# A change to a kernel

A Trainium2 kernel in raw Bass. Each change is traced through the code before it is run; then its result is given, and at the end why.

## The inputs

From the reference program:

~~~python
kernel_name = 'mk_adaln_ffn_d1_seqx_r8_603a12'
~~~

The reference program's inputs, by name, type and shape:

~~~text
x: float32 [128, 32, 512]
cond_128: float32 [128, 128]
L0_cond_W0: float32 [128, 128]
L0_cond_b0: float32 [128]
L0_cond_W1: float32 [128, 128]
L0_cond_b1: float32 [128]
L0_cond_W2: float32 [128, 8]
L0_cond_b2: float32 [8]
L0_cond_weight: float32 [8, 32, 32, 1]
L0_cond_bias_k: float32 [8, 32]
L0_ffn_w_gate: float32 [1376, 512]
L0_ffn_w_up: float32 [1376, 512]
L0_ffn_w_down: float32 [512, 1376]
~~~

## The kernel

This version passes the check below.

~~~python
import concourse.bass as bass
from concourse import mybir
from contextlib import ExitStack
P = 128
GROUP = 32
B, C, D = 128, 32, 512
BT = P // C
TILES = B // BT
K = 8
OQ = P // (BT * K)
F = 1376
FG = F // GROUP
SLICES = [16, 16, 11]
OFF = [0, 512, 1024]
DG = D // GROUP
DC = D // P
FC = (F + P - 1) // P
FP = FC * P
ROWS = (F + P - 1) // P
LAST = F - (ROWS - 1) * P
EXP16 = 0x7F80
MIN16 = 27 << 7
BIAS16 = 7 << 7
QMAX = 240.0
def adaln_mx_ffn(nc, x, cond, W0, b0, W1, b1, W2, b2, cw, cb, wg, wu, wd, out):
    f32, bf16, f8 = mybir.dt.float32, mybir.dt.bfloat16, mybir.dt.float8e4
    i32, i16 = mybir.dt.int32, mybir.dt.int16
    ALU, ACT, AX = mybir.AluOpType, mybir.ActivationFunctionType, mybir.AxisListType
    x_rows = x.rearrange("(t b) c d -> (b c) t d", b=BT)
    out_rows = out.rearrange("(t b) c d -> (b c) t d", b=BT)
    with ExitStack() as ctx:
        def sb(name, shape, dt):
            return ctx.enter_context(nc.sbuf_tensor(name, shape, dt))
        def pb(name, shape, dt):
            return ctx.enter_context(nc.psum_tensor(name, shape, dt))
        def sem(name):
            return ctx.enter_context(nc.semaphore(name))
        X = sb("X", [P, TILES * D], f32)
        wgT = sb("wgT", [P, DC, F], bf16)
        wuT = sb("wuT", [P, DC, F], bf16)
        wdT = sb("wdT", [P, FC, D], bf16)
        RING = 6
        wnat = sb("wnat", [P, RING, 2, D], f32)
        dnat = sb("dnat", [P, DC, F], f32)
        wq8 = sb("wq8", [P, F], f8)
        wq16 = sb("wq16", [P, F], bf16)
        wd16 = sb("wd16", [P, FP], bf16)
        wmax = sb("wmax", [P, FG], f32)
        wexp = sb("wexp", [P, FG], i16)
        wsc = sb("wsc", [P, 3, FG], bf16)
        winv = sb("winv", [P, FG], f32)
        identf = sb("identf", [P, P], f32)
        ident = sb("ident", [P, P], bf16)
        bdmask = sb("bdmask", [P, BT, C], f32)
        pick_t = sb("pick_t", [P, TILES], f32)
        pick_b = sb("pick_b", [P, BT], f32)
        condn = sb("condn", [P, P], f32)
        condT = sb("condT", [P, P], f32)
        w0s = sb("w0s", [P, P], f32)
        w1s = sb("w1s", [P, P], f32)
        w2s = sb("w2s", [P, K], f32)
        b0c = sb("b0c", [P, 1], f32)
        b1c = sb("b1c", [P, 1], f32)
        b2r = sb("b2r", [P, K], f32)
        h0T = sb("h0T", [P, P], f32)
        h1T = sb("h1T", [P, P], f32)
        logit = sb("logit", [P, K], f32)
        lmax = sb("lmax", [P, 1], f32)
        eatt = sb("eatt", [P, K], f32)
        esum = sb("esum", [P, 1], f32)
        erec = sb("erec", [P, 1], f32)
        att = sb("att", [P, K], f32)
        attm = sb("attm", [P, OQ, BT, K], f32)
        attR = sb("attR", [P, OQ, TILES], f32)
        cwbd = sb("cwbd", [P, C // OQ, P], f32)
        cbbd = sb("cbbd", [BT * K, P], f32)
        aggT = sb("aggT", [P, TILES, C], f32)
        abias = sb("abias", [P, TILES], f32)
        bd = sb("bd", [P, BT, C], f32)
        c32 = sb("c32", [P, D], f32)
        xmax = sb("xmax", [P, DG], f32)
        xexp = sb("xexp", [P, DG], i16)
        xsc = sb("xsc", [P, DG], bf16)
        xinv = sb("xinv", [P, DG], f32)
        xq8 = sb("xq8", [P, D], f8)
        xq16 = sb("xq16", [P, D], bf16)
        xd16 = sb("xd16", [P, D], bf16)
        xT = sb("xT", [P, 2, DC, P], bf16)
        h32 = sb("h32", [P, 2, F], f32)
        hmax = sb("hmax", [P, FG], f32)
        hexp = sb("hexp", [P, FG], i16)
        hsc = sb("hsc", [P, 2, FG], bf16)
        hinv = sb("hinv", [P, FG], f32)
        hq8 = sb("hq8", [P, F], f8)
        hq16 = sb("hq16", [P, F], bf16)
        hd16 = sb("hd16", [P, FP], bf16)
        hT = sb("hT", [P, 2, FC, P], bf16)
        yo = sb("yo", [P, 2, D], f32)
        G = [pb(f"G{n}", [P, 512], f32) for n in range(2)]
        U = [pb(f"U{n}", [P, 512], f32) for n in range(2)]
        Y = pb("Y", [P, 512], f32)
        CP = pb("CP", [P, 512], f32)
        TA = pb("TA", [P, 1024], bf16)
        GB = G[0][:, :].bitcast(bf16)
        AGG, AGG_AT = 2, 5
        x_first, x_second, x_rest = sem("x_first"), sem("x_second"), sem("x_rest")
        cond_in, cwb_in = sem("cond_in"), sem("cwb_in")
        mlp_in = [sem(f"mlp_in{n}") for n in range(3)]
        w_in = [sem(f"w_in{n}") for n in range(RING)]
        d_in = [sem(f"d_in{n}") for n in range(4)]
        pool_c = sem("pool_c")
        logit_r = sem("logit_r")
        dve_c = sem("dve_c")
        act_c = sem("act_c")
        pe_c = sem("pe_c")
        wmax_r, wexp_r, wsc_r, winv_r = sem("wmax_r"), sem("wexp_r"), sem("wsc_r"), sem("winv_r")
        wa_r, wconv_r, wclamp_r, wq_r, wt_r, wt_out = (sem(n) for n in (
            "wa_r", "wconv_r", "wclamp_r", "wq_r", "wt_r", "wt_out"))
        wdt_r = sem("wdt_r")
        gu_r = sem("gu_r")
        silu_r = sem("silu_r")
        mul_r = sem("mul_r")
        hmax_r = sem("hmax_r")
        hexp_r, hsc_r, hinv_r = sem("hexp_r"), sem("hsc_r"), sem("hinv_r")
        ha_r = sem("ha_r")
        hconv_r, hclamp_r = sem("hconv_r"), sem("hclamp_r")
        hq_r = sem("hq_r")
        ht_r = sem("ht_r")
        y_r, y_out, yo_r = sem("y_r"), sem("y_out"), sem("yo_r")
        bd_r, c_r, c_out = sem("bd_r"), sem("c_r"), sem("c_out")
        xmax_r, xexp_r, xsc_r, xinv_r = sem("xmax_r"), sem("xexp_r"), sem("xsc_r"), sem("xinv_r")
        xa_r, xconv_r, xclamp_r, xq_r = sem("xa_r"), sem("xconv_r"), sem("xclamp_r"), sem("xq_r")
        xt_r = sem("xt_r")
        hclamp_go, xclamp_go, hconv_go, xconv_go, sp_go = (sem(n) for n in (
            "hclamp_go", "xclamp_go", "hconv_go", "xconv_go", "sp_go"))
        stored = [sem(f"stored{n}") for n in range(2)]
        block = ctx.enter_context(nc.Block())
        def gj(ap, g):
            return ap.rearrange("p (g j) -> p g j", g=g)
        def jg(ap, g):
            return ap.rearrange("p (j g) -> p g j", g=g)
        def per_group(ap, g):
            return ap.unsqueeze(2).broadcast_to([P, g, GROUP])
        def wide(ap):
            return ap[:, 0:1024].rearrange("p (s j g) -> p s j g", s=2, g=16)
        def wide_scale(ap):
            return ap[:, 0:32].rearrange("p (s g) -> p s g", s=2).unsqueeze(2).broadcast_to([P, 2, GROUP, 16])
        def tail(ap):
            return ap[:, 1024:F].rearrange("p (j g) -> p j g", g=SLICES[2])
        def tail_scale(ap):
            return ap[:, 32:FG].unsqueeze(1).broadcast_to([P, GROUP, SLICES[2]])
        def wide_groups(ap):
            return ap[:, 0:1024].rearrange("p (s j g) -> p s g j", s=2, g=16)
        def wide_natural(ap):
            return ap[:, 0:1024].rearrange("p (s g j) -> p s g j", s=2, g=16)
        def upper(ap):
            return ap.bitcast(i16).rearrange("p (n two) -> p n two", two=2)[:, :, 1]
        def pairs(n):
            return n + max(0, n - ROWS)
        class At:
            def __init__(self, base, reg=None):
                self.base, self.reg, self.par = base, reg, base % 2
            def lin(self, k, c):
                v = k * self.base + c
                return v if self.reg is None else self.reg * (2 * k) + v
            def has(self, d):
                return self.reg is not None or 0 <= self.base + d < TILES
        def wait(eng, s, at, k, c):
            if at.reg is not None or k * at.base + c > 0:
                eng.wait_ge(s, at.lin(k, c))
        def pass_waits(eng, s):
            eng.sem_inc(s, 1)
        START = (0, 1, 2, "logits", 3, "softmax", 4, "spread", 5, 6, 7, "aggregate", At(-3), 8)
        MIDDLE = START + (9, At(-2), 10, At(-1), 11, 12)
        SP_ORDER = MIDDLE + (13, 14, At(0), 15, At(1), 16, At(2))
        PE_ORDER = MIDDLE + (At(0), At(1), At(2))
        ACT_ORDER = MIDDLE + ("convert 12", "convert 13", At(0), "convert 14", At(1), At(2))
        POOL_ORDER = MIDDLE + (13, 14, At(0), At(1), At(2))
        DVE_ORDER = START + (9, At(-2), 10, "round -2", At(-1), 11, "round -1", 12, 13, 14, At(0), 15, At(1), 16,
                             At(2))
        def prologue(weights, events, step, order):
            events["mlp"]()
            for item in order:
                if isinstance(item, str) and item in events:
                    events[item]()
                elif isinstance(item, int):
                    weights(item)
                elif isinstance(item, At):
                    step(item)
        nothing = {name: lambda: None for name in ("mlp", "logits", "softmax", "spread", "aggregate")}
        def run(eng, step):
            step(At(3))
            with eng.Fori(0, (TILES - 8) // 2) as r:
                for u in range(2):
                    step(At(4 + u, r))
            for i in range(TILES - 4, TILES + 3):
                step(At(i))
        def scales(dve, mx, ex, sc, inv, mx_r, mx_n, ex_r, sc_r, inv_r, used_r, used_n, at, k):
            def exponent():
                wait(dve, mx_r, at, *mx_n)
                dve.tensor_scalar(ex, upper(mx), EXP16, None, ALU.bitwise_and).then_inc(ex_r, 1)
            def scale():
                wait(dve, ex_r, at, 1, k)
                dve.tensor_scalar(sc.bitcast(i16), ex, float(MIN16), float(-BIAS16), ALU.max, ALU.add).then_inc(sc_r, 1)
            def inverse():
                wait(dve, sc_r, at, 1, k)
                wait(dve, used_r, at, *used_n)
                dve.tensor_scalar(inv.bitcast(i32), sc.bitcast(i16), -65536.0, float(254 << 23),
                                  ALU.mult, ALU.add).then_inc(inv_r, 1)
            return exponent, scale, inverse
        @block.sync
        def _(sp):
            def load_rows(r):
                n = P if r < ROWS - 1 else LAST
                if r >= RING:
                    sp.wait_ge(wclamp_r, r - RING + 1)
                for m, w in enumerate((wg, wu)):
                    sp.dma_start(wnat[0:n, r % RING, m, :], w[r * P:r * P + n, :]).then_inc(w_in[r % RING], 16)
            def load_experts(bl):
                for q in range(OQ):
                    r = (q * BT + bl) * K
                    sp.dma_start(cwbd[r:r + K, :, C * bl:C * bl + C],
                                 cw[:, q * C // OQ:(q + 1) * C // OQ, :]).then_inc(cwb_in, 16)
                sp.dma_start(cbbd[K * bl:K * bl + K, C * bl:C * bl + C], cb).then_inc(cwb_in, 16)
            load_rows(0)
            sp.dma_start(w1s[:, :], W1).then_inc(mlp_in[1], 16)
            sp.dma_start(b1c[:, :], b1.rearrange("(p a) -> p a", a=1)).then_inc(mlp_in[1], 16)
            load_rows(1)
            sp.dma_start(w2s[:, :], W2).then_inc(mlp_in[2], 16)
            sp.dma_start(b2r[:, :], b2.rearrange("(a k) -> a k", a=1).broadcast_to([P, K])).then_inc(mlp_in[2], 16)
            for r in range(2, RING):
                load_rows(r)
            sp.wait_ge(pool_c, 8)
            for bl in range(BT):
                load_experts(bl)
                if bl == BT - 2:
                    load_rows(RING)
            sp.dma_start(X[:, 0:4 * D].rearrange("p (t d) -> p t d", d=D), x_rows[:, 0:4, :]).then_inc(x_first, 16)
            for r in range(RING + 1, ROWS):
                load_rows(r)
            for n in range(DC):
                sp.dma_start(dnat[:, n, :], wd[n * P:(n + 1) * P, :]).then_inc(d_in[n], 16)
            for n in range(4, TILES, 4):
                sp.dma_start(X[:, n * D:(n + 4) * D].rearrange("p (t d) -> p t d", d=D),
                             x_rows[:, n:n + 4, :]).then_inc(x_second if n == 4 else x_rest, 16)
            def weights(n):
                if n - 2 >= ROWS:
                    sp.wait_ge(wq_r, pairs(n - 1))
                    c = (n - 2 - ROWS) * P
                    sp.dma_start_transpose(wdT[:, :, c:c + P], wd16[:, :]).then_inc(wdt_r, 16)
            def step(at):
                if at.has(1):
                    slot = (at.par + 1) % 2
                    wait(sp, xq_r, at, 1, 2)
                    pass_waits(sp, sp_go)
                    wait(sp, gu_r, at, 3, 0)
                    pass_waits(sp, sp_go)
                    sp.dma_start_transpose(xT[:, slot, :, :], xd16[:, :]).then_inc(xt_r, 16)
                if at.has(-1):
                    slot = (at.par + 1) % 2
                    if at.base == 1:
                        sp.wait_ge(pool_c, 14)
                    wait(sp, hq_r, at, 2, 0)
                    pass_waits(sp, sp_go)
                    wait(sp, y_r, at, 1, -2)
                    pass_waits(sp, sp_go)
                    sp.dma_start_transpose(hT[:, slot, :, :], hd16[:, :]).then_inc(ht_r, 16)
                if at.has(-3):
                    wait(sp, yo_r, at, 1, -2)
                    slot = (at.par + 1) % 2
                    sp.dma_start(out_rows[:, bass.ds(at.lin(1, -3), 1), :],
                                 yo[:, slot:slot + 1, :]).then_inc(stored[slot], 16)
            prologue(weights, nothing, step, SP_ORDER)
            run(sp, step)
            for n in range(2):
                sp.wait_ge(stored[n], 16 * (TILES // 2 + 1))
        @block.gpsimd
        def _(pool):
            pool.memset(wd16[:, F:FP], 0.0).then_inc(pool_c, 1)
            pool.memset(identf[:, :], 0.0).then_inc(pool_c, 1)
            pool.memset(ident[:, :], 0.0).then_inc(pool_c, 1)
            pool.wait_ge(pool_c, 3)
            pool.affine_select(out=identf[:, :], in_=identf[:, :], compare_op=ALU.not_equal, fill=1.0,
                               base=0, pattern=[[-1, P]], channel_multiplier=1).then_inc(pool_c, 1)
            pool.affine_select(out=ident[:, :], in_=ident[:, :], compare_op=ALU.not_equal, fill=1.0,
                               base=0, pattern=[[-1, P]], channel_multiplier=1).then_inc(pool_c, 1)
            pool.memset(cwbd[:, :, :], 0.0).then_inc(pool_c, 1)
            pool.memset(attR[:, :, :], 0.0).then_inc(pool_c, 1)
            pool.memset(cbbd[:, :], 0.0).then_inc(pool_c, 1)
            pool.memset(bdmask[:, :, :], 0.0).then_inc(pool_c, 1)
            pool.wait_ge(pool_c, 9)
            for bl in range(BT):
                pool.memset(bdmask[C * bl:C * bl + C, bl, :], 1.0).then_inc(pool_c, 1)
                pool.wait_ge(pool_c, 10 + bl)
            pool.memset(hd16[:, F:FP], 0.0).then_inc(pool_c, 1)
            def weights(n):
                if n >= ROWS + 4:
                    return
                pool.wait_ge(winv_r, n + 1)
                if n < ROWS:
                    v, g = wnat[:, n % RING, :, :].rearrange("p m (g j) -> p (m g) j", j=GROUP), 2 * DG
                else:
                    v, g = gj(dnat[:, n - ROWS, :], FG), FG
                pool.tensor_tensor(v, v, per_group(winv[:, 0:g], g), ALU.mult).then_inc(wa_r, 1)
            def step(at):
                if at.has(3):
                    if at.base == -3:
                        pool.wait_ge(dve_c, 11 + OQ)
                        pool.wait_ge(pool_c, 13)
                    wait(pool, c_r, at, 1, 3)
                    pool.tensor_tensor(bd[:, :, :], aggT[:, bass.ds(at.lin(1, 3), 1), :].broadcast_to([P, BT, C]),
                                       bdmask[:, :, :], ALU.mult).then_inc(bd_r, 1)
                if at.has(-1):
                    wait(pool, hinv_r, at, 1, 0)
                    h = h32[:, (at.par + 1) % 2, :]
                    pool.tensor_tensor(wide(h), wide(h), wide_scale(hinv[:, :]), ALU.mult).then_inc(ha_r, 1)
                    pool.tensor_tensor(tail(h), tail(h), tail_scale(hinv[:, :]), ALU.mult).then_inc(ha_r, 1)
                if at.has(2):
                    wait(pool, xinv_r, at, 1, 3)
                    v = gj(c32[:, :], DG)
                    pool.tensor_tensor(v, v, per_group(xinv[:, :], DG), ALU.mult).then_inc(xa_r, 1)
                if at.has(-3):
                    wait(pool, y_out, at, 1, -2)
                    slot = (at.par + 1) % 2
                    pool.tensor_tensor(yo[:, slot, :], yo[:, slot, :], X[:, bass.ds(at.lin(D, -3 * D), D)],
                                       ALU.add).then_inc(yo_r, 1)
            prologue(weights, nothing, step, POOL_ORDER)
            run(pool, step)
        @block.scalar
        def _(act):
            act.dma_start(condn[:, :], cond).then_inc(cond_in, 16)
            act.dma_start(w0s[:, :], W0).then_inc(mlp_in[0], 16)
            act.dma_start(b0c[:, :], b0.rearrange("(p a) -> p a", a=1)).then_inc(mlp_in[0], 16)
            def mlp():
                act.wait_ge(pe_c, 2)
                act.activation(h0T[:, :], Y[:, 0:P], ACT.Gelu, bias=b0c[:, 0:1]).then_inc(act_c, 1)
                act.wait_ge(pe_c, 3)
                act.activation(h1T[:, :], Y[:, 0:P], ACT.Gelu, bias=b1c[:, 0:1]).then_inc(act_c, 1)
            def logits():
                act.wait_ge(dve_c, 5)
                act.activation(eatt[:, :], logit[:, :], ACT.Exp, accum_out=esum[:, 0:1]).then_inc(act_c, 1)
            def convert(n):
                width = 2 * D if n < ROWS else F
                act.wait_ge(wclamp_r, pairs(n + 1))
                if n:
                    act.wait_ge(wq_r, pairs(n))
                act.activation(wq16[:, 0:width], wq8[:, 0:width], ACT.Copy).then_inc(wconv_r, 1)
            def weights(n):
                if n >= 1:
                    convert(n - 1)
                if n >= 2:
                    rows_out(n - 2)
            def rows_out(r):
                s = min(r // 4, 2)
                g, g0 = SLICES[s], 4 * r - OFF[s] // GROUP
                ng = min(4, g - g0)
                for m, (bank, wT) in enumerate(((TA, wgT), (GB, wuT))):
                    act.wait_ge(wt_r, 2 * r + m + 1)
                    dst = wT[:, :, OFF[s]:OFF[s] + g * GROUP].rearrange("p k (j g) -> p k g j", g=g)
                    act.activation(dst[:, :, g0:g0 + ng, :],
                                   bank[:, 0:DC * P].rearrange("p (k g j) -> p k g j", k=DC, g=4)[:, :, 0:ng, :],
                                   ACT.Copy).then_inc(wt_out, 1)
            def silu(at, s):
                wait(act, gu_r, at, 3, s + 1)
                wait(act, hclamp_r, at, 1, -1)
                o, w = OFF[s], SLICES[s] * GROUP
                act.activation(h32[:, at.par, o:o + w], G[(at.par + s) % 2][:, 0:w], ACT.Silu).then_inc(silu_r, 1)
            def step(at):
                if at.has(0):
                    silu(at, 0)
                if at.has(-3):
                    wait(act, y_r, at, 1, -2)
                    slot = (at.par + 1) % 2
                    n = 16 * ((at.base - 3) // 2 + 1)
                    act.wait_ge(stored[slot], n if at.reg is None else at.reg * 16 + n)
                    act.activation(yo[:, slot, :], Y[:, :], ACT.Copy).then_inc(y_out, 1)
                if at.has(0):
                    silu(at, 1)
                    silu(at, 2)
                if at.has(-1):
                    wait(act, hclamp_r, at, 1, 0)
                    wait(act, hq_r, at, 2, -2)
                    pass_waits(act, hconv_go)
                    act.activation(hq16[:, :], hq8[:, :], ACT.Copy).then_inc(hconv_r, 1)
                if at.has(3):
                    if at.base == -3:
                        act.wait_ge(dve_c, 11 + OQ)
                    wait(act, c_r, at, 1, 4)
                    wait(act, xclamp_r, at, 1, 3)
                    act.activation(c32[:, :], CP[:, :], ACT.Identity,
                                   bias=abias[:, bass.ds(at.lin(1, 3), 1)]).then_inc(c_out, 1)
                if at.has(2):
                    wait(act, xclamp_r, at, 1, 3)
                    wait(act, xq_r, at, 1, 2)
                    pass_waits(act, xconv_go)
                    act.activation(xq16[:, :], xq8[:, :], ACT.Copy).then_inc(xconv_r, 1)
            prologue(weights, {**nothing, "mlp": mlp, "logits": logits,
                               "convert 11": lambda: convert(11), "convert 12": lambda: convert(12),
                               "convert 13": lambda: convert(13), "convert 14": lambda: convert(14)}, step, ACT_ORDER)
            run(act, step)
        @block.vector
        def _(dve):
            for n in range(2):
                dve.sem_inc(stored[n], 16)
            dve.wait_ge(pool_c, 5)
            ib = identf[:, :].rearrange("p (t b) -> p t b", b=BT)
            dve.tensor_reduce(pick_t[:, :], ib, AX.X, ALU.add).then_inc(dve_c, 1)
            dve.tensor_reduce(pick_b[:, :], ib.rearrange("p t b -> p b t"), AX.X, ALU.add).then_inc(dve_c, 1)
            def mlp():
                dve.wait_ge(pe_c, 1)
                dve.tensor_copy(condT[:, :], Y[:, 0:P]).then_inc(dve_c, 1)
            def logits():
                dve.wait_ge(pe_c, 4)
                dve.wait_ge(mlp_in[2], 32)
                dve.tensor_tensor(logit[:, :], Y[:, 0:K], b2r[:, :], ALU.add).then_inc(logit_r, 1)
                dve.wait_ge(logit_r, 1)
                dve.tensor_reduce(lmax[:, :], logit[:, :], AX.X, ALU.max).then_inc(dve_c, 1)
                dve.wait_ge(dve_c, 4)
                dve.tensor_scalar(logit[:, :], logit[:, :], lmax[:, 0:1], None, ALU.subtract).then_inc(dve_c, 1)
            def softmax():
                dve.wait_ge(act_c, 3)
                dve.reciprocal(erec[:, :], esum[:, :]).then_inc(dve_c, 1)
                dve.wait_ge(dve_c, 6)
                dve.tensor_scalar(att[:, :], eatt[:, :], erec[:, 0:1], None, ALU.mult).then_inc(dve_c, 1)
                dve.wait_ge(dve_c, 7)
                dve.tensor_tensor(attm[:, :, :, :].rearrange("p q b k -> p b q k"),
                                  att[:, :].unsqueeze(1).unsqueeze(1).broadcast_to([P, BT, OQ, K]),
                                  pick_b[:, :].unsqueeze(2).unsqueeze(3).broadcast_to([P, BT, OQ, K]),
                                  ALU.mult).then_inc(dve_c, 1)
            def spread():
                dve.wait_ge(pe_c, 5)
                dve.wait_ge(pool_c, 8)
                for q in range(OQ):
                    r = q * BT * K
                    dve.tensor_copy(attR[r:r + BT * K, q, :], Y[r:r + BT * K, 0:TILES]).then_inc(dve_c, 1)
            def aggregate():
                dve.wait_ge(pe_c, 6)
                outs = aggT[:, :, :].rearrange("p t (q o) -> p o q t", q=OQ)
                for n in range(2):
                    dve.tensor_copy(outs[:, 4 * n:4 * n + 4, :, :],
                                    U[n][:, :].rearrange("p (o q t) -> p o q t", q=OQ, t=TILES)).then_inc(dve_c, 1)
                dve.tensor_copy(abias[:, :], Y[:, 0:TILES]).then_inc(dve_c, 1)
            def tile_scales(n):
                down = n - ROWS
                g = 2 * DG if down < 0 else FG
                if down < 0:
                    dve.wait_ge(w_in[n % RING], 32 * (n // RING + 1))
                    src = wnat[:, n % RING, :, :].rearrange("p m (g j) -> p (m g) j", j=GROUP)
                else:
                    dve.wait_ge(d_in[down], 16)
                    src = gj(dnat[:, down, :], FG)
                dve.tensor_reduce(wmax[:, 0:g], src, AX.X, ALU.max, apply_absolute_value=True).then_inc(wmax_r, 1)
                return scales(dve, wmax[:, 0:g], wexp[:, 0:g], wsc[:, n % 3, 0:g], winv[:, 0:g], wmax_r, (1, 1),
                              wexp_r, wsc_r, winv_r, wa_r, (1, 0), At(n), 1)
            def round8(n):
                dve.wait_ge(wa_r, n + 1)
                if n:
                    dve.wait_ge(wconv_r, n)
                src = wnat[:, n % RING, :, :].rearrange("p m d -> p (m d)") if n < ROWS else dnat[:, n - ROWS, :]
                dve.tensor_scalar(wide_groups(wq8[:, :]), wide_natural(src), QMAX, -QMAX, ALU.min, ALU.max,
                                  saturate=False).then_inc(wclamp_r, 1)
                if n >= ROWS:
                    dve.tensor_scalar(jg(wq8[:, 1024:F], SLICES[2]), gj(src[:, 1024:F], SLICES[2]), QMAX, -QMAX, ALU.min, ALU.max,
                                      saturate=False).then_inc(wclamp_r, 1)
            def rescale(n):
                dve.wait_ge(wconv_r, n + 1)
                if n > ROWS:
                    dve.wait_ge(wdt_r, 16 * (n - ROWS))
                elif n:
                    dve.wait_ge(wt_r, 2 * n)
                sc = wsc[:, n % 3, :]
                dve.tensor_tensor(wide(wd16[:, :]), wide(wq16[:, :]), wide_scale(sc), ALU.mult).then_inc(wq_r, 1)
                if n >= ROWS:
                    dve.tensor_tensor(tail(wd16[:, :]), tail(wq16[:, :]), tail_scale(sc), ALU.mult).then_inc(wq_r, 1)
            def weights(n):
                steps = tile_scales(n) if n < ROWS + 4 else ()
                for k, part in enumerate(steps):
                    part()
                    if k == 0 and n >= 2:
                        rescale(n - 2)
                if n >= ROWS + 4:
                    rescale(n - 2)
                if 1 <= n < ROWS + 5:
                    round8(n - 1)
            def mul(at, s):
                wait(dve, silu_r, at, 3, s + 1)
                o, w = OFF[s], SLICES[s] * GROUP
                dve.tensor_tensor(h32[:, at.par, o:o + w], h32[:, at.par, o:o + w], U[(at.par + s) % 2][:, 0:w],
                                  ALU.mult).then_inc(mul_r, 1)
            def round_x(at):
                wait(dve, xa_r, at, 1, 3)
                wait(dve, xconv_r, at, 1, 2)
                pass_waits(dve, xclamp_go)
                dve.tensor_scalar(jg(xq8[:, :], DG), gj(c32[:, :], DG), QMAX, -QMAX, ALU.min, ALU.max,
                                  saturate=False).then_inc(xclamp_r, 1)
            def step(at):
                h = h32[:, at.par, :]
                if at.has(1):
                    wait(dve, xconv_r, at, 1, 2)
                    wait(dve, xt_r, at, 16, 16)
                    dve.tensor_tensor(xd16[:, :].rearrange("p (j g) -> p j g", g=DG),
                                      xq16[:, :].rearrange("p (j g) -> p j g", g=DG),
                                      xsc[:, :].unsqueeze(1).broadcast_to([P, GROUP, DG]), ALU.mult).then_inc(xq_r, 1)
                if at.has(2):
                    wait(dve, c_out, at, 1, 3)
                    dve.tensor_reduce(xmax[:, :], gj(c32[:, :], DG), AX.X, ALU.max,
                                      apply_absolute_value=True).then_inc(xmax_r, 1)
                if at.has(0):
                    mul(at, 0)
                if at.has(2):
                    for part in scales(dve, xmax[:, :], xexp[:, :], xsc[:, :], xinv[:, :], xmax_r, (1, 3),
                                       xexp_r, xsc_r, xinv_r, xa_r, (1, 2), at, 3):
                        part()
                if at.has(0):
                    mul(at, 1)
                if at.has(-1):
                    wait(dve, ha_r, at, 2, 0)
                    wait(dve, hconv_r, at, 1, -1)
                    pass_waits(dve, hclamp_go)
                    dve.tensor_scalar(hq8[:, :], h32[:, (at.par + 1) % 2, :], QMAX, -QMAX, ALU.min, ALU.max,
                                      saturate=False).then_inc(hclamp_r, 1)
                if at.has(0):
                    wait(dve, mul_r, at, 3, 2)
                    dve.tensor_reduce(hmax[:, 0:32].rearrange("p (s g) -> p s g", s=2), wide_groups(h),
                                      AX.X, ALU.max, apply_absolute_value=True).then_inc(hmax_r, 1)
                    mul(at, 2)
                if at.has(2) and at.base >= 0:
                    round_x(at)
                if at.has(0):
                    wait(dve, mul_r, at, 3, 3)
                    dve.tensor_reduce(hmax[:, 32:FG], jg(h[:, 1024:F], SLICES[2]), AX.X, ALU.max,
                                      apply_absolute_value=True).then_inc(hmax_r, 1)
                if at.has(0):
                    for part in scales(dve, hmax[:, :], hexp[:, :], hsc[:, at.par, :], hinv[:, :], hmax_r, (2, 2),
                                       hexp_r, hsc_r, hinv_r, ha_r, (2, 0), at, 1):
                        part()
                if at.has(-1):
                    wait(dve, hconv_r, at, 1, 0)
                    wait(dve, ht_r, at, 16, -16)
                    sc = hsc[:, (at.par + 1) % 2, :]
                    dve.tensor_tensor(wide(hd16[:, :]), wide(hq16[:, :]), wide_scale(sc), ALU.mult).then_inc(hq_r, 1)
                    dve.tensor_tensor(tail(hd16[:, :]), tail(hq16[:, :]), tail_scale(sc), ALU.mult).then_inc(hq_r, 1)
            prologue(weights, {"mlp": mlp, "logits": logits, "softmax": softmax, "spread": spread,
                               "aggregate": aggregate, "round -2": lambda: round_x(At(-2)),
                           "round -1": lambda: round_x(At(-1))}, step, DVE_ORDER)
            run(dve, step)
        @block.tensor
        def _(pe):
            def mlp():
                pe.wait_ge(cond_in, 16)
                pe.wait_ge(pool_c, 5)
                pe.matmul(Y[:, 0:P], condn[:, :], identf[:, :], start=True, stop=True).then_inc(pe_c, 1)
                pe.wait_ge(dve_c, 3)
                pe.wait_ge(mlp_in[0], 32)
                pe.matmul(Y[:, 0:P], w0s[:, :], condT[:, :], start=True, stop=True).then_inc(pe_c, 1)
                pe.wait_ge(act_c, 1)
                pe.wait_ge(mlp_in[1], 32)
                pe.matmul(Y[:, 0:P], w1s[:, :], h0T[:, :], start=True, stop=True).then_inc(pe_c, 1)
                pe.wait_ge(act_c, 2)
                pe.wait_ge(mlp_in[2], 32)
                pe.matmul(Y[:, 0:K], h1T[:, :], w2s[:, :], start=True, stop=True).then_inc(pe_c, 1)
            def softmax():
                pe.wait_ge(dve_c, 8)
                pe.matmul(Y[:, 0:TILES], attm[:, :, :, :].rearrange("p q b k -> p (q b k)"), pick_t[:, :],
                          start=True, stop=True).then_inc(pe_c, 1)
            def spread():
                pe.wait_ge(dve_c, 8 + OQ)
                pe.wait_ge(cwb_in, 16 * (OQ + 1) * BT)
                pe.matmul(Y[:, 0:TILES], cbbd[:, :], attR[0:BT * K, 0, :], start=True, stop=True)
            def weights(n):
                if AGG_AT <= n < AGG_AT + AGG:
                    for o in range(8 * (n - AGG_AT) // AGG, 8 * (n + 1 - AGG_AT) // AGG):
                        last = pe.matmul(U[o // 4][:, (o % 4) * P:(o % 4 + 1) * P], cwbd[:, o, :],
                                         attR[:, :, :].rearrange("p q t -> p (q t)"), start=True, stop=True)
                    if n == AGG_AT + AGG - 1:
                        last.then_inc(pe_c, 1)
                if n >= 2:
                    transposes(n - 2)
            def transposes(n):
                pe.wait_ge(wq_r, pairs(n + 1))
                for m, bank in enumerate((TA, GB)):
                    if n:
                        pe.wait_ge(wt_out, 2 * n - 1 + m)
                    for k in range(DC):
                        last = pe.transpose(bank[:, k * P:(k + 1) * P], wd16[:, m * D + k * P:m * D + (k + 1) * P],
                                            ident[:, :])
                    last.then_inc(wt_r, 1)
            def gate_up(at, s):
                wait(pe, mul_r, at, 3, s - 1)
                if s == 0:
                    wait(pe, xt_r, at, 16, 16)
                w = SLICES[s] * GROUP
                slot = (at.par + s) % 2
                for k in range(DC):
                    for bank, wT in ((G[slot], wgT), (U[slot], wuT)):
                        last = pe.matmul(bank[:, 0:w], xT[:, at.par, k, :], wT[:, k, OFF[s]:OFF[s] + w],
                                         start=(k == 0), stop=(k == DC - 1))
                last.then_inc(gu_r, 1)
            def down(at):
                wait(pe, ht_r, at, 16, -16)
                wait(pe, y_out, at, 1, -2)
                for c in range(FC):
                    n = P if c < FC - 1 else LAST
                    last = pe.matmul(Y[:, :], hT[0:n, at.par, c, :], wdT[0:n, c, :], start=(c == 0),
                                     stop=(c == FC - 1))
                last.then_inc(y_r, 1)
            def step(at):
                if at.base == 0:
                    pe.wait_ge(wt_out, 2 * ROWS)
                if at.has(0):
                    gate_up(at, 0)
                    gate_up(at, 1)
                if at.has(3):
                    if at.base == -3:
                        pe.wait_ge(x_first, 16)
                    if at.base == 1:
                        pe.wait_ge(x_second, 16)
                    if at.base == 3:
                        pe.wait_ge(x_rest, 16 * (TILES // 4 - 2))
                    wait(pe, bd_r, at, 1, 4)
                    wait(pe, c_out, at, 1, 3)
                    pe.matmul(CP[:, :], bd[:, :, :].rearrange("p b o -> p (b o)"), X[:, bass.ds(at.lin(D, 3 * D), D)],
                              start=True, stop=True).then_inc(c_r, 1)
                if at.has(0):
                    gate_up(at, 2)
                if at.base == 2:
                    pe.wait_ge(wdt_r, 16 * DC)
                    pe.wait_ge(dve_c, 11 + OQ)
                if at.has(-2):
                    down(at)
            prologue(weights, {**nothing, "mlp": mlp, "softmax": softmax, "spread": spread}, step, PE_ORDER)
            run(pe, step)
_INS = ['x', 'cond_128', 'L0_cond_W0', 'L0_cond_b0', 'L0_cond_W1', 'L0_cond_b1', 'L0_cond_W2', 'L0_cond_b2',
        'L0_cond_weight', 'L0_cond_bias_k', 'L0_ffn_w_gate', 'L0_ffn_w_up', 'L0_ffn_w_down']
_OUTS = [((128, 32, 512), 'float32')]
def kernel(**inputs):
    import numpy as _np
    import concourse.bacc as _bacc
    from concourse import mybir as _mybir
    from concourse.bass_utils import run_bass_kernel_spmd as _run
    nc = _bacc.Bacc("TRN2", target_bir_lowering=False, num_devices=1)
    arrays, args = {}, []
    for name in _INS:
        a = _np.ascontiguousarray(inputs[name])
        if name == 'L0_cond_weight':
            a = a.reshape(a.shape[:3])
        arrays[f"in_{name}_dram"] = a
        args.append(nc.dram_tensor(f"in_{name}_dram", a.shape, _mybir.dt.from_np(a.dtype), kind="ExternalInput").ap())
    for i, (shape, dtype) in enumerate(_OUTS):
        dt = _mybir.dt.from_np(_np.dtype(dtype))
        args.append(nc.dram_tensor(f"out_{i}_dram", shape, dt, kind="ExternalOutput").ap())
    adaln_mx_ffn(nc, *args)
    r = _run(nc, [arrays], core_ids=[0])
    return r.results[0]["out_0_dram"]
~~~

## The check

Each version is built for the chip and then run in the instruction-level simulator with its race detector on. The run must end, and the outputs must be finite and agree with the reference within bounds. A version can fail by a data race, a semaphore race, a deadlock, NaN or inf, wrong values, a read of memory that it has not written, or a refusal by the build. The simulator fills memory that was never written with NaN and refuses most reads of bytes that still belong to an earlier tile.

## Change 1, to the kernel above

~~~diff
--- before.py
+++ after.py
@@ -44,7 +44,7 @@
         dnat = sb("dnat", [P, DC, F], f32)
         wq8 = sb("wq8", [P, F], f8)
         wq16 = sb("wq16", [P, F], bf16)
-        wd16 = sb("wd16", [P, FP], bf16)
+        wd16 = sb("wd16", [P, 2, FP], bf16)
         wmax = sb("wmax", [P, FG], f32)
         wexp = sb("wexp", [P, FG], i16)
         wsc = sb("wsc", [P, 3, FG], bf16)
@@ -116,7 +116,7 @@
         wmax_r, wexp_r, wsc_r, winv_r = sem("wmax_r"), sem("wexp_r"), sem("wsc_r"), sem("winv_r")
         wa_r, wconv_r, wclamp_r, wq_r, wt_r, wt_out = (sem(n) for n in (
             "wa_r", "wconv_r", "wclamp_r", "wq_r", "wt_r", "wt_out"))
-        wdt_r = sem("wdt_r")
+        wdt_r = [sem(f"wdt_r{n}") for n in range(2)]
         gu_r = sem("gu_r")
         silu_r = sem("silu_r")
         mul_r = sem("mul_r")
@@ -172,11 +172,11 @@
             eng.sem_inc(s, 1)
         START = (0, 1, 2, "logits", 3, "softmax", 4, "spread", 5, 6, 7, "aggregate", At(-3), 8)
         MIDDLE = START + (9, At(-2), 10, At(-1), 11, 12)
-        SP_ORDER = MIDDLE + (13, 14, At(0), 15, At(1), 16, At(2))
+        SP_ORDER = MIDDLE + (13, At(0), 14, At(1), 15, 16, At(2))
         PE_ORDER = MIDDLE + (At(0), At(1), At(2))
-        ACT_ORDER = MIDDLE + ("convert 12", "convert 13", At(0), "convert 14", At(1), At(2))
-        POOL_ORDER = MIDDLE + (13, 14, At(0), At(1), At(2))
-        DVE_ORDER = START + (9, At(-2), 10, "round -2", At(-1), 11, "round -1", 12, 13, 14, At(0), 15, At(1), 16,
+        ACT_ORDER = MIDDLE + ("convert 12", At(0), "convert 13", At(1), "convert 14", At(2))
+        POOL_ORDER = MIDDLE + (13, At(0), At(1), 14, At(2))
+        DVE_ORDER = START + (9, At(-2), 10, "round -2", At(-1), 11, "round -1", 12, 13, At(0), 14, At(1), 15, 16,
                              At(2))
         def prologue(weights, events, step, order):
             events["mlp"]()
@@ -247,7 +247,7 @@
                 if n - 2 >= ROWS:
                     sp.wait_ge(wq_r, pairs(n - 1))
                     c = (n - 2 - ROWS) * P
-                    sp.dma_start_transpose(wdT[:, :, c:c + P], wd16[:, :]).then_inc(wdt_r, 16)
+                    sp.dma_start_transpose(wdT[:, :, c:c + P], wd16[:, n % 2, :]).then_inc(wdt_r[n % 2], 16)
             def step(at):
                 if at.has(1):
                     slot = (at.par + 1) % 2
@@ -276,7 +276,7 @@
                 sp.wait_ge(stored[n], 16 * (TILES // 2 + 1))
         @block.gpsimd
         def _(pool):
-            pool.memset(wd16[:, F:FP], 0.0).then_inc(pool_c, 1)
+            pool.memset(wd16[:, :, F:FP], 0.0).then_inc(pool_c, 1)
             pool.memset(identf[:, :], 0.0).then_inc(pool_c, 1)
             pool.memset(ident[:, :], 0.0).then_inc(pool_c, 1)
             pool.wait_ge(pool_c, 3)
@@ -464,14 +464,12 @@
                                       saturate=False).then_inc(wclamp_r, 1)
             def rescale(n):
                 dve.wait_ge(wconv_r, n + 1)
-                if n > ROWS:
-                    dve.wait_ge(wdt_r, 16 * (n - ROWS))
-                elif n:
-                    dve.wait_ge(wt_r, 2 * n)
+                if n > 1:
+                    dve.wait_ge(*((wt_r, 2 * (n - 1)) if n < ROWS + 2 else (wdt_r[n % 2], 16)))
                 sc = wsc[:, n % 3, :]
-                dve.tensor_tensor(wide(wd16[:, :]), wide(wq16[:, :]), wide_scale(sc), ALU.mult).then_inc(wq_r, 1)
+                dve.tensor_tensor(wide(wd16[:, n % 2, :]), wide(wq16[:, :]), wide_scale(sc), ALU.mult).then_inc(wq_r, 1)
                 if n >= ROWS:
-                    dve.tensor_tensor(tail(wd16[:, :]), tail(wq16[:, :]), tail_scale(sc), ALU.mult).then_inc(wq_r, 1)
+                    dve.tensor_tensor(tail(wd16[:, n % 2, :]), tail(wq16[:, :]), tail_scale(sc), ALU.mult).then_inc(wq_r, 1)
             def weights(n):
                 steps = tile_scales(n) if n < ROWS + 4 else ()
                 for k, part in enumerate(steps):
@@ -582,7 +580,7 @@
                     if n:
                         pe.wait_ge(wt_out, 2 * n - 1 + m)
                     for k in range(DC):
-                        last = pe.transpose(bank[:, k * P:(k + 1) * P], wd16[:, m * D + k * P:m * D + (k + 1) * P],
+                        last = pe.transpose(bank[:, k * P:(k + 1) * P], wd16[:, n % 2, m * D + k * P:m * D + (k + 1) * P],
                                             ident[:, :])
                     last.then_inc(wt_r, 1)
             def gate_up(at, s):
@@ -624,7 +622,8 @@
                 if at.has(0):
                     gate_up(at, 2)
                 if at.base == 2:
-                    pe.wait_ge(wdt_r, 16 * DC)
+                    for done in wdt_r:
+                        pe.wait_ge(done, 16 * DC // 2)
                     pe.wait_ge(dve_c, 11 + OQ)
                 if at.has(-2):
                     down(at)
~~~

### Trace

1. Hunks in order.
 - `wd16` becomes `[P, 2, FP]`, which adds 2816 B per partition.
 - `wdt_r` becomes two semaphores.
 - The SP, ACT, POOL and DVE orders interleave weight items 13 to 16 with At(0), At(1) and At(2).
 - The SP transpose reads slot `n % 2` and increments `wdt_r[n % 2]`.
 - The Pool memset covers both tails.
 - `rescale` waits for the user of tile n-2, not n-1, and writes slot `n % 2`.
 - PE transposes read slot `n % 2`.
 - PE waits on both `wdt_r` before the first `down`.

2. Constants: ROWS = 11, LAST = 96, FC = 11, FP = 1408, FG = 43, TILES = 32, OQ = 4. Tiles 0..10 are gate/up rows and 11..14 are down rows. pairs(11)=11, pairs(12)=13, pairs(13)=15, pairs(14)=17, pairs(15)=19.

3. Space. X 65536, the three weight tensors 33280, wnat 24576, dnat 22016, wq8+wq16 4128 and wd16 5632 make 155168. The small tensors through cbbd bring 166164, through bd 170900, and through xT 177748. Adding h32 gives 188756, the h scales through hd16 give 196302, hT 201934 and yo 206030. The Trainium skill puts the usable size at about 208 KiB, so about 6,800 B remain before small padding. One more semaphore is used.

4. Shapes. `wd16[:, n % 2, :]` drops the middle axis, so `wide` and `tail` see [P, 1408] as before. The slot step is 2816 B = 88 × 32, so later buffers keep their 32-byte alignment, as does slot 1. The transpose source is [128, 1408] bf16 and the destination is unchanged. `pool.memset(wd16[:, :, F:FP], 0.0)` is a legal 3-D SBUF write.

5. Do reader and writer agree on the slot? `rescale(t)` writes t % 2 and PE `transposes(t)` reads t % 2. SP `weights(n)` carries tile n-2 and reads n % 2, which has the same parity: n=13 reads slot 1, written by rescale(11), and n=14 reads slot 0, written by rescale(12). Columns 0..1023 come from `wide`, 1024..1375 from `tail`, and 1376..1407 from the memset. SP passed `sp.wait_ge(pool_c, 8)` before any transpose, which covers both tails.

6. Can `rescale` overwrite a slot still being read? Tiles 0 and 1 are first uses. For n=2 the wait is wt_r ≥ 2, the end of transposes(0); n=6 waits for 10, the end of transposes(4). n=11 waits for 20 (transposes(9), slot 1) and n=12 for 22 (transposes(10), slot 0). n=13 waits `wdt_r[1]` ≥ 16, tile 11's DMA; n=14 waits `wdt_r[0]` ≥ 16, tile 12's. Each wait names exactly the slot's last reader.

7. Could partial counts of two DMAs fill one 16? On `wdt_r[1]` the DMAs are tiles 11 and 13. SP issues tile 13 after wq_r ≥ 17, which comes from rescale(13), and that ran after `wdt_r[1]` ≥ 16. Tiles 12 and 14 chain likewise. DMAs 11 and 12 may overlap, but they count on different semaphores, which is what the Trainium skill asks of in-flight slots. The PE total of 16*4//2 = 32 on each means all four landed. All transposes issue from SP, so there is one transposing stream.

8. Single-copy buffers beside wd16. `convert(n)` writes wq16 after wq_r ≥ pairs(n), when rescale(n-1) has finished. `round8(n)` writes wq8 after wconv_r ≥ n. `winv` is rewritten after wa_r ≥ n. `wsc` has three slots: weights(14) writes slot 2 after rescale(11) in weights(13), behind its wait wexp_r ≥ 15 on an instruction issued after rescale(11), while rescale(12) and (13) use slots 0 and 1. None of these relied on the dropped wait.

9. Does the new order deadlock before At(0)? DVE weights(13) does rescale(11), needing wconv_r ≥ 12 (ACT item 12), then inverse 13 with wa_r ≥ 13 (Pool 12), then round8(12). ACT "convert 12" needs wclamp_r ≥ 15 and wq_r ≥ 13, both from that DVE item. Pool 13 needs winv_r ≥ 14, also from it. SP 13 needs wq_r ≥ 13. All are met before any At(0).

10. At(0). DVE xq needs xconv_r ≥ 2 (ACT At(-1)) and xt_r ≥ 16 (SP At(-1)). SP then transposes tile 1. PE needs wt_out ≥ 22, from ACT item 12, and xt_r ≥ 16; its CP matmul needs bd_r ≥ 4, the first Pool At(0) operation. DVE `round_x` needs xa_r ≥ 3, from Pool At(0). No engine has a later weight item before these.

11. Middle. DVE 14 needs wconv_r ≥ 13 ("convert 12", before ACT At(0)), wt_r ≥ 22, and wa_r ≥ 14 (Pool 13). It gives wq_r 15 and wclamp_r 17. ACT "convert 13" needs 17 and 15; SP 14 needs 15. Both follow At(0) on their engines, just as DVE 14 does.

12. At(1). Pool goes there directly: hinv_r ≥ 1 is from DVE At(0), and xinv_r ≥ 4 from DVE At(1). DVE needs xt_r ≥ 32 (SP At(0)), c_out ≥ 4 (ACT At(0)), ha_r ≥ 2 (Pool At(1)) and hconv_r ≥ 1 (ACT At(1)). SP needs gu_r ≥ 3, pool_c 14 and hq_r ≥ 2. Does anything here require Pool 14 or convert 14? Apart from pool_c, which Pool raises in its setup, the waits listed name only step semaphores, so no cycle arises.

13. End. DVE 15: rescale(13) needs wconv_r ≥ 14 ("convert 13") and `wdt_r[1]` ≥ 16 (SP 13); round8(14) needs wa_r ≥ 15, from Pool 14, whose winv_r ≥ 15 came in DVE 14. ACT "convert 14" needs wclamp_r ≥ 19 and wq_r ≥ 17, both from DVE 15. DVE 16 needs wconv_r ≥ 15 and `wdt_r[0]` ≥ 16. SP 15 and 16 need 17 and 19. PE At(2) can start its gate/up work; its `down` then waits for both 32s, from SP items ahead of SP At(2). It also needs ht_r ≥ 16, from SP At(1).

14. The G[0] bank is shared by GB transposes and gate_up, still separated by `pe.wait_ge(wt_out, 2 * ROWS)`. At(0) to At(2) do not touch wq8, wq16, wd16, dnat or winv, so the interleaving creates no new sharing.

15. Weighing: no fault was found in slots, counts, order or space. The riskiest access is rescale(13) and (14) overwriting a slot that a DMA transpose reads, closed by `(wdt_r[n % 2], 16)`. The forecast is that the run ends with correct values.

Verdict before the run: it passes the check (chance of passing: 92 in 100).

### Result

The version passed the check.

## Why change 1 passed

A near version failed with a semaphore race:

~~~text
SemaphoreRace: DVE (I-1212) waits for semaphore $133 wdt_r >= 32, which can be met by SP (I-127) (incremented it to 32) and also by SP (I-139) (incremented it to 48): on hardware the wait may pass after either.
~~~

From that version to this one:

~~~diff
--- before.py
+++ after.py
@@ -117,5 +117,5 @@
         wa_r, wconv_r, wclamp_r, wq_r, wt_r, wt_out = (sem(n) for n in (
             "wa_r", "wconv_r", "wclamp_r", "wq_r", "wt_r", "wt_out"))
-        wdt_r = sem("wdt_r")
+        wdt_r = [sem(f"wdt_r{n}") for n in range(2)]
         gu_r = sem("gu_r")
         silu_r = sem("silu_r")
@@ -248,5 +248,5 @@
                     sp.wait_ge(wq_r, pairs(n - 1))
                     c = (n - 2 - ROWS) * P
-                    sp.dma_start_transpose(wdT[:, :, c:c + P], wd16[:, n % 2, :]).then_inc(wdt_r, 16)
+                    sp.dma_start_transpose(wdT[:, :, c:c + P], wd16[:, n % 2, :]).then_inc(wdt_r[n % 2], 16)
             def step(at):
                 if at.has(1):
@@ -466,5 +466,5 @@
                 dve.wait_ge(wconv_r, n + 1)
                 if n > 1:
-                    dve.wait_ge(*((wt_r, 2 * (n - 1)) if n < ROWS + 2 else (wdt_r, 16 * (n - 1 - ROWS))))
+                    dve.wait_ge(*((wt_r, 2 * (n - 1)) if n < ROWS + 2 else (wdt_r[n % 2], 16)))
                 sc = wsc[:, n % 3, :]
                 dve.tensor_tensor(wide(wd16[:, n % 2, :]), wide(wq16[:, :]), wide_scale(sc), ALU.mult).then_inc(wq_r, 1)
@@ -623,5 +623,6 @@
                     gate_up(at, 2)
                 if at.base == 2:
-                    pe.wait_ge(wdt_r, 16 * DC)
+                    for done in wdt_r:
+                        pe.wait_ge(done, 16 * DC // 2)
                     pe.wait_ge(dve_c, 11 + OQ)
                 if at.has(-2):
~~~

The place most easily broken is the reuse of a `wd16` slot that a transposing DMA may still be reading. `rescale(13)` overwrites tile 11's slot 1 and `rescale(14)` tile 12's slot 0.

With two slots, SP may issue tile 13's DMA once `rescale(13)` has raised `wq_r` to 17. That step waits only for tile 11's DMA, so tile 12's may still be in flight. The near version counted all of them on one `wdt_r`; for n = 14 its wait `16 * (n - 1 - ROWS)` is 32. The message says that this 32 can be met by I-127 (to 32) or I-139 (to 48). Each DMA adds 16 and SP issues those of tiles 11, 12 and 13 in that order, so these are the DMAs of tiles 12 and 13.

Here `.then_inc(wdt_r[n % 2], 16)` and `(wdt_r[n % 2], 16)` give each slot its own count. Tile 13's DMA cannot raise `wdt_r[0]`. On one semaphore the next DMA is issued only after the wait for the previous one has passed.

A rule that suffices here is one semaphore per in-flight slot. It comes from the Trainium skill's page on DMA. The message reports the race on the shared semaphore, where tile 13's increment is ordered neither after the wait for 32 nor after tile 12's increment. The original `wdt_r` was safe because the single `wd16` made each `rescale` wait for the preceding DMA.

The trace in hindsight. The forecast was right. Step 7 decided it: it asked whether partial counts of two DMAs could fill one 16, and closed that with the chain from `wdt_r[1]` ≥ 16 through `rescale(13)` and wq_r ≥ 17 to tile 13's DMA. The near version's message confirms that this was the real risk.

Recounted: 206030 B used, about 6,800 B left; waits of 20, 22, 16 and 16 for n = 11 to 14; 32 on each `wdt_r` before `down`.

The pass settles, for the simulator, the reordered prologue of steps 9 to 13 and the space sum. No step rested on left-out lines. A run on a chip: not run.

To carry over. When a single buffer read by DMAs becomes two slots, check whether two of those DMAs can now be in flight on one completion semaphore, and whether every wait on it can be met only by the DMA that it means.
